# Layer 0 adjacency-tile copies moved from the Pool engine to the Activation engine, interleaved with the casts and PSUM evacuations; Pool loops regrouped

A Trainium2 kernel in raw Bass, reviewed for correctness before it was run.

## The reference

~~~python
import numpy as np
import jax
import jax.numpy as jnp
def _softmax(x, axis=-1):
    return jax.nn.softmax(x, axis=axis)
def _gelu(x):
    return jax.nn.gelu(x, approximate=True)
def _silu(x):
    return jax.nn.silu(x)
def _sigmoid(x):
    return jax.nn.sigmoid(x)
def _layernorm(x, axis=-1, eps=1e-05):
    m = jnp.mean(x, axis=axis, keepdims=True)
    v = jnp.var(x, axis=axis, keepdims=True)
    return (x - m) / jnp.sqrt(v + eps)
def _scatter_add(tgt, idx, src, axis=0):
    return tgt.at[idx].add(src)
def _segment_sum(src, seg, n):
    return jax.ops.segment_sum(src, seg, n)
kernel_name = 'mk_adj_resnorm_d4_adj_r2_ec2223'
def setup_inputs(seed: int=0):
    np.random.seed(seed)
    _w = jnp.asarray
    def _rec_inputs():
        import jax
        import jax.numpy as jnp
        _gk = jax.random.key(seed)
        x = -0.0002928 + 1 * jax.random.normal(jax.random.fold_in(_gk, 1), (3327, 256), jnp.float32)
        _a = jax.random.bernoulli(jax.random.fold_in(_gk, 2), 0.00480914, (3327, 3327))
        _af = _a.astype(jnp.float32)
        adj = _af
        return (x, adj)
    x, adj = _rec_inputs()
    def _L0_gnn_setup():
        import jax, jax.numpy as jnp
        import numpy as np
        N = 4096
        D_IN = 256
        HEADS = 8
        DPH = 256 // HEADS
        EDGE_P = 0.01
        key = jax.random.key(seed)
        k1, k2, k3 = jax.random.split(key, 3)
        H = jax.random.normal(k1, (N, D_IN), dtype=jnp.float32)
        adj = (jax.random.uniform(k2, (N, N)) < EDGE_P).astype(jnp.float32)
        limit = float(np.sqrt(6.0 / (D_IN + DPH)))
        W = jax.random.uniform(k3, (HEADS, D_IN, DPH), jnp.float32, -limit, limit)
        b = jnp.zeros((HEADS, DPH), jnp.float32)
        return {'H': H, 'adj': adj, 'W': W, 'b': b}
    _L0_gnn_all = _L0_gnn_setup()
    _L0_gnn_in = {k: v for k, v in _L0_gnn_all.items() if k in ('W', 'b')}
    del _L0_gnn_all
    def _L1_gnn_setup():
        import jax, jax.numpy as jnp
        import numpy as np
        N = 3072
        D_IN = 256
        D_OUT = 256
        DENSITY = 0.005
        key = jax.random.key(seed)
        ks = jax.random.split(key, 12)
        x = jax.random.normal(ks[0], (N, D_IN), dtype=jnp.float32)
        adj_a = (jax.random.uniform(ks[1], (N, N)) < DENSITY).astype(jnp.float32)
        adj_b = (jax.random.uniform(ks[2], (N, N)) < DENSITY).astype(jnp.float32)
        W_sa = jax.random.normal(ks[3], (D_IN, D_OUT), dtype=jnp.float32) * (1.414 / np.sqrt(D_IN + D_OUT))
        a_sa = jax.random.normal(ks[4], (1, 2 * D_OUT), dtype=jnp.float32) * (1.414 / np.sqrt(1 + 2 * D_OUT))
        stdv = 1.0 / np.sqrt(D_OUT)
        W_gcnb = jax.random.uniform(ks[5], (D_IN, D_OUT), minval=-stdv, maxval=stdv, dtype=jnp.float32)
        b_gcnb = jax.random.uniform(ks[6], (D_OUT,), minval=-stdv, maxval=stdv, dtype=jnp.float32)
        s = 1.0 / np.sqrt(2 * D_IN)
        Wa = jax.random.uniform(ks[7], (1, 2 * D_IN), minval=-s, maxval=s, dtype=jnp.float32)
        ba = jax.random.uniform(ks[8], (1,), minval=-s, maxval=s, dtype=jnp.float32)
        Wb = jax.random.uniform(ks[9], (1, 2 * D_IN), minval=-s, maxval=s, dtype=jnp.float32)
        bb = jax.random.uniform(ks[10], (1,), minval=-s, maxval=s, dtype=jnp.float32)
        return {'x': x, 'adj_a': adj_a, 'adj_b': adj_b, 'W_sa': W_sa, 'a_sa': a_sa, 'W_gcnb': W_gcnb, 'b_gcnb': b_gcnb, 'Wa': Wa, 'ba': ba, 'Wb': Wb, 'bb': bb}
    _L1_gnn_all = _L1_gnn_setup()
    _L1_gnn_in = {k: v for k, v in _L1_gnn_all.items() if k in ('W_sa', 'a_sa', 'W_gcnb', 'b_gcnb', 'Wa', 'ba', 'Wb', 'bb')}
    del _L1_gnn_all
    def _L2_gnn_setup():
        import jax, jax.numpy as jnp
        import numpy as np
        N = 4096
        F_IN = 256
        F_OUT = 256
        DENSITY = 0.01
        key = jax.random.key(seed)
        k_x, k_adj, k_w, k_b = jax.random.split(key, 4)
        input_features = jax.random.normal(k_x, (N, F_IN), dtype=jnp.float32)
        adj = (jax.random.uniform(k_adj, (N, N)) < DENSITY).astype(jnp.float32)
        idx = jnp.arange(N)
        adj = adj.at[idx, idx].set(1.0)
        W = jax.random.normal(k_w, (F_IN, F_OUT), dtype=jnp.float32) / np.sqrt(F_IN)
        b = jax.random.normal(k_b, (F_OUT,), dtype=jnp.float32) * 0.01
        return {'input_features': input_features, 'adj': adj, 'W': W, 'b': b}
    _L2_gnn_all = _L2_gnn_setup()
    _L2_gnn_in = {k: v for k, v in _L2_gnn_all.items() if k in ('W', 'b')}
    del _L2_gnn_all
    def _L3_gnn_setup():
        import jax, jax.numpy as jnp
        import numpy as np
        N, IN_F, OUT_F = (4096, 256, 256)
        HID = OUT_F // 2
        key = jax.random.key(seed)
        ks = jax.random.split(key, 6)
        x = jax.random.normal(ks[0], (N, IN_F), dtype=jnp.float32)
        adj = jax.random.uniform(ks[1], (N, N), dtype=jnp.float32)
        W1 = jax.random.normal(ks[2], (HID, IN_F), dtype=jnp.float32) * np.sqrt(2.0 / IN_F)
        b1 = jnp.zeros((HID,), dtype=jnp.float32)
        W2 = jax.random.normal(ks[3], (OUT_F, HID), dtype=jnp.float32) * np.sqrt(2.0 / HID)
        b2 = jnp.zeros((OUT_F,), dtype=jnp.float32)
        return {'x': x, 'adj': adj, 'W1': W1, 'b1': b1, 'W2': W2, 'b2': b2}
    _L3_gnn_all = _L3_gnn_setup()
    _L3_gnn_in = {k: v for k, v in _L3_gnn_all.items() if k in ('W1', 'b1', 'W2', 'b2')}
    del _L3_gnn_all
    return {'x': x, 'adj': adj, 'L0_gnn_W': _L0_gnn_in['W'], 'L0_gnn_b': _L0_gnn_in['b'], 'L1_gnn_W_sa': _L1_gnn_in['W_sa'], 'L1_gnn_a_sa': _L1_gnn_in['a_sa'], 'L1_gnn_W_gcnb': _L1_gnn_in['W_gcnb'], 'L1_gnn_b_gcnb': _L1_gnn_in['b_gcnb'], 'L1_gnn_Wa': _L1_gnn_in['Wa'], 'L1_gnn_ba': _L1_gnn_in['ba'], 'L1_gnn_Wb': _L1_gnn_in['Wb'], 'L1_gnn_bb': _L1_gnn_in['bb'], 'L2_gnn_W': _L2_gnn_in['W'], 'L2_gnn_b': _L2_gnn_in['b'], 'L3_gnn_W1': _L3_gnn_in['W1'], 'L3_gnn_b1': _L3_gnn_in['b1'], 'L3_gnn_W2': _L3_gnn_in['W2'], 'L3_gnn_b2': _L3_gnn_in['b2']}
def reference(x, adj, L0_gnn_W, L0_gnn_b, L1_gnn_W_sa, L1_gnn_a_sa, L1_gnn_W_gcnb, L1_gnn_b_gcnb, L1_gnn_Wa, L1_gnn_ba, L1_gnn_Wb, L1_gnn_bb, L2_gnn_W, L2_gnn_b, L3_gnn_W1, L3_gnn_b1, L3_gnn_W2, L3_gnn_b2):
    import jax
    import jax.numpy as jnp
    def _L0_gnn_ref(H, adj, W, b):
        import jax, jax.numpy as jnp
        import numpy as np
        N = 4096
        D_IN = 256
        HEADS = 8
        DPH = 256 // HEADS
        EDGE_P = 0.01
        H_ = jnp.einsum('nd,hde->hne', H, W)
        out = jnp.einsum('nm,hme->hne', adj, H_) + b[:, None, :]
        return jnp.transpose(out, (1, 0, 2)).reshape(H.shape[0], HEADS * DPH)
    def _L1_gnn_ref(x, adj_a, adj_b, W_sa, a_sa, W_gcnb, b_gcnb, Wa, ba, Wb, bb):
        import jax, jax.numpy as jnp
        import numpy as np
        N = 3072
        D_IN = 256
        D_OUT = 256
        DENSITY = 0.005
        type_sum_a = adj_a @ x
        type_sum_b = adj_b @ x
        attn_a = jax.nn.sigmoid(jnp.concatenate([type_sum_a, x], axis=1) @ Wa.T + ba)
        attn_b = jax.nn.sigmoid(jnp.concatenate([type_sum_b, x], axis=1) @ Wb.T + bb)
        h = x @ W_sa
        Hd = h.shape[1]
        s_left = h @ a_sa[0, :Hd]
        s_right = h @ a_sa[0, Hd:]
        scores = s_left[:, None] + s_right[None, :]
        e = jnp.where(adj_a != 0, jnp.exp(-jax.nn.leaky_relu(scores, 0.01)), 0.0)
        attn = e / (jnp.sum(e, axis=1, keepdims=True) + 1e-05)
        x_a = attn @ h
        x_b = adj_b @ (x @ W_gcnb) + b_gcnb
        return jax.nn.sigmoid(attn_a * x_a + attn_b * x_b)
    def _L2_gnn_ref(input_features, adj, W, b):
        import jax, jax.numpy as jnp
        import numpy as np
        N = 4096
        F_IN = 256
        F_OUT = 256
        DENSITY = 0.01
        A = (adj != 0).astype(input_features.dtype)
        hidden = input_features @ W + b
        deg = jnp.sum(A, axis=0)
        return A @ hidden / deg[:, None]
    def _L3_gnn_ref(x, adj, W1, b1, W2, b2):
        import jax, jax.numpy as jnp
        import numpy as np
        N, IN_F, OUT_F = (4096, 256, 256)
        HID = OUT_F // 2
        h = x @ W1.T + b1
        h = h @ W2.T + b2
        A = adj + jnp.eye(adj.shape[0], dtype=adj.dtype)
        rowsum = A.sum(axis=1)
        r_inv_sqrt = jnp.power(rowsum, -0.5)
        r_inv_sqrt = jnp.where(jnp.isinf(r_inv_sqrt), 0.0, r_inv_sqrt)
        A = r_inv_sqrt[:, None] * A * r_inv_sqrt[None, :]
        return A.astype(jnp.float32) @ h.astype(jnp.float32)
    x = _layernorm(x + _L0_gnn_ref(x, adj, L0_gnn_W, L0_gnn_b), axis=-1)
    x = _layernorm(x + _L1_gnn_ref(x, adj, adj, L1_gnn_W_sa, L1_gnn_a_sa, L1_gnn_W_gcnb, L1_gnn_b_gcnb, L1_gnn_Wa, L1_gnn_ba, L1_gnn_Wb, L1_gnn_bb), axis=-1)
    x = _layernorm(x + _L2_gnn_ref(x, adj, L2_gnn_W, L2_gnn_b), axis=-1)
    x = _layernorm(x + _L3_gnn_ref(x, adj, L3_gnn_W1, L3_gnn_b1, L3_gnn_W2, L3_gnn_b2), axis=-1)
    return x
_drawn_inputs = setup_inputs
def setup_inputs(seed=0):
    import zlib
    import numpy as np
    out = dict(_drawn_inputs(seed))
    spreads = {'L0_gnn_b': (0.0, 0.1), 'L3_gnn_b1': (0.0, 0.1), 'L3_gnn_b2': (0.0, 0.1)}
    factors = {'L1_gnn_a_sa': 3.586, 'L1_gnn_b_gcnb': 6.831, 'L1_gnn_Wa': 3.363, 'L2_gnn_b': 3.285}
    for name, (base, spread) in spreads.items():
        noise = np.random.default_rng([zlib.crc32(name.encode()), seed]).standard_normal(out[name].shape)
        drawn = base * np.exp(spread * noise) if base else spread * noise
        out[name] = jnp.asarray(drawn.astype(out[name].dtype))
    for name, factor in factors.items():
        out[name] = (out[name] * factor).astype(out[name].dtype)
    return out
~~~

## The kernel before

This version passed the check below.

Parts that the change does not touch are left out, as marked.

~~~python
import concourse.bass as bass
from concourse import mybir
from contextlib import ExitStack
def four_graph_layers(nc, x, adj, w0, b0, w_sa, a_sa, w_gcn, b_gcn, wa, ba, wb, bb, w2, b2,
                      w31, b31, w32, b32, out):
    F32, BF16, F16 = mybir.dt.float32, mybir.dt.bfloat16, mybir.dt.float16
    U8, I32 = mybir.dt.uint8, mybir.dt.int32
    ALU, ACT, AX = mybir.AluOpType, mybir.ActivationFunctionType, mybir.AxisListType
    P = 128
    N, D = x.shape
    NB = (N + P - 1) // P
    NP = NB * P
    TAIL = N - (NB - 1) * P
    TAIL_A = TAIL // 16 * 16
    Q = NB // 2
    PAIRS = (Q - 1) // 2
    WIDE, NARROW = 512, 256
    CH = NP // WIDE + 1
    HALVES = NP // NARROW
    HEADS, DPH = w0.shape[0], w0.shape[2]
    EPS = 1e-5
    XS = 2.0 ** 11
    US = 2.0 ** 10
    EXPONENT = 0x7F800000
# ... lines 25 to 32 left out
    with ctx:
        def sb(name, shape, dt):
            return ctx.enter_context(nc.sbuf_tensor(name, shape, dt))
        def sem(name):
            return ctx.enter_context(nc.semaphore(name))
        adj_t = sb("adj_t", [P, NB, NP], U8)
        x32 = sb("x32", [P, NB, D], F32)
        xs = sb("xs", [P, NB, 2, D], F16)
        zone = sb("zone", [P, 2 * NP * 2 * 2], BF16)
        raw = zone[:, 0:4 * NP].bitcast(F32).rearrange("p (s n) -> p s n", s=2)
        rawb = zone[:, 4 * NP:8 * NP].rearrange("p (s n) -> p s n", s=4)
        ds = zone[:, 0:4 * NP].bitcast(F16).rearrange("p (m t d) -> p m t d", m=NB, t=2)
        bs = zone[:, 4 * NP:8 * NP].bitcast(F16).rearrange("p (m t d) -> p m t d", m=NB, t=2)
        w02 = sb("w02", [P, 2, D], F32)
# ... lines 47 to 62 left out
        slb = sb("slb", [P, WIDE], F32)
        ring = sb("ring", [P, 2, 2, WIDE], BF16)
        m1u = sb("m1u", [P, 2, 2, WIDE], U8)
        t = sb("t", [P, 2, D], F32)
        columns = sb("columns", [P, 13, NB], F32)
        (rowsum, slc, nsr, dcol, bcol, q2, ccol, rcol, degb, r3, r3x, r3b, qcol) = (columns[:, i, :] for i in range(13))
        sxcol, onecol = ccol, rcol
        halfparts = sb("halfparts", [P, 3, NB, 2], F16)
# ... lines 71 to 73 left out
        def piece(*shape):
# ... lines 75 to 78 left out
            ap = little[:, taken[0] - size:taken[0]]
            return ap if len(shape) == 1 else ap.rearrange("p (a b) -> p a b", a=shape[0])
        vcol, kcol, mxc, bab, b31c = piece(4), piece(4), piece(4), piece(2), piece(1)
        st, mv, ve, rstd = piece(2, 6), piece(2, 2), piece(2), piece(2)
# ... lines 83 to 85 left out
        pairs = [ctx.enter_context(nc.psum_tensor(f"sum{i}", [P, 2, WIDE], F32)) for i in range(3)]
        prod = ctx.enter_context(nc.psum_tensor("prod", [P, WIDE], F32))
        small = ctx.enter_context(nc.psum_tensor("small", [P, WIDE], F32))
        turned = pairs[2][:, :, :].bitcast(BF16)
        PZ, PU2, PU1 = pairs[1], pairs[2], pairs[0]
        prodv = prod[:, :].rearrange("p (b d) -> p b d", b=2)
        t_asa = zt[:, 0, :]
# ... lines 93 to 97 left out
        x_loaded, w_loaded, w2_loaded, wx_loaded = sem("x_loaded"), sem("w_loaded"), sem("w2_loaded"), sem("wx_loaded")
        raw_loaded = [sem("raw_loaded0"), sem("raw_loaded1")]
        out_stored = sem("out_stored")
        const_made = sem("const_made")
        prep_dve, prep_pe, prep_read, prep_pool = sem("prep_dve"), sem("prep_pe"), sem("prep_read"), sem("prep_pool")
        cast_done, quad_done, adj_kept = sem("cast_done"), sem("quad_done"), sem("adj_kept")
        tile0, tile_z, tile_u2, tile_u1 = sem("tile0"), sem("tile_z"), sem("tile_u2"), sem("tile_u1")
        step_done = sem("step_done")
        zt_ready, u2_ready, ut_ready = sem("zt_ready"), sem("u2_ready"), sem("ut_ready")
        prod_done, aff_done, y_done, st_done, mv_done = (sem("prod_done"), sem("aff_done"), sem("y_done"),
# ... lines 108 to 120 left out
        block = ctx.enter_context(nc.Block())
        def wait(eng, s, value):
            if isinstance(value, int) and value <= 0:
                return
            eng.wait_ge(s, value)
        def wait_apart(eng, s, value):
            eng.wait_ge(s, value)
            eng.sem_inc(waits_apart, 1)
        def sweep(eng, step, spots):
            step(0, 0, False)
            j = 0
            while j < PAIRS:
                if j in spots:
                    spots[j]()
                k = j + 1
                while k < PAIRS - 1 and k not in spots:
                    k += 1
                if k - j > 1:
                    with eng.Fori(j, k) as r:
                        step(2 * r + 1, 1, False)
                        step(2 * r + 2, 0, False)
                else:
                    step(2 * j + 1, 1, False)
                    step(2 * j + 2, 0, j == PAIRS - 1)
                j = k
        def chunks(eng, body):
            body(0, 0, WIDE)
            with eng.Fori(0, 2) as i:
                body(2 * i + 1, 1, WIDE)
                body(2 * i + 2, 0, WIDE)
            body(5, 1, WIDE)
            body(6, 0, NARROW)
        def first(c):
            return isinstance(c, int) and c == 0
        @block.sync
        def _(sp):
# ... lines 157 to 159 left out
            sp.dma_start(x32[TAIL_A:TAIL, NB - 1, :], x[(NB - 1) * P + TAIL_A:N, :]).then_inc(x_loaded, 16)
            sp.dma_start(raw[:, 0, 0:N], adj[0:P, :]).then_inc(raw_loaded[0], 16)
            sp.dma_start(raw[:, 1, 0:N], adj[P:2 * P, :]).then_inc(raw_loaded[1], 16)
            with sp.Fori(1, HALVES - 1) as h:
                for s in range(2):
                    sp.wait_ge(cast_done, 2 * h - 1 + s)
                    sp.dma_start(raw[:, s, 0:N], adj[bass.ds((2 * h + s) * P, P), :]).then_inc(raw_loaded[s], 16)
            sp.wait_ge(cast_done, NB - 3)
            sp.dma_start(raw[:, 0, 0:N], adj[(NB - 2) * P:(NB - 1) * P, :]).then_inc(raw_loaded[0], 16)
            sp.wait_ge(cast_done, NB - 2)
            sp.dma_start(raw[0:TAIL_A, 1, 0:N], adj[(NB - 1) * P:(NB - 1) * P + TAIL_A, :]).then_inc(raw_loaded[1], 16)
            sp.dma_start(raw[TAIL_A:TAIL, 1, 0:N], adj[(NB - 1) * P + TAIL_A:N, :]).then_inc(raw_loaded[1], 16)
            sp.wait_ge(y_done, NB)
            sp.dma_start(w02[:, :, :], w2.rearrange("(k p) o -> p k o", p=P)).then_inc(w2_loaded, 16)
            sp.dma_start(bias02[:, :], b2.partition_broadcast(P)).then_inc(w2_loaded, 16)
            sp.wait_ge(dot_done, 2 * NB)
            sp.dma_start(vrow[:, 0, :], wa[0, D:2 * D].partition_broadcast(P)).then_inc(wx_loaded, 16)
            sp.dma_start(vrow[:, 1, :], wb[0, D:2 * D].partition_broadcast(P)).then_inc(wx_loaded, 16)
            with sp.Fori(0, CH - 1) as c:
                sp.wait_ge(x_done, 3 * NB + 4 * c + 4)
                sp.dma_start(out[bass.ds(c * WIDE, WIDE), :].rearrange("(b p) d -> p b d", p=P),
                             x32[:, bass.ds(4 * c, 4), :]).then_inc(out_stored, 16)
            sp.wait_ge(x_done, 4 * NB)
            sp.dma_start(out[(NB - 2) * P:(NB - 1) * P, :], x32[:, NB - 2, :]).then_inc(out_stored, 16)
            sp.dma_start(out[(NB - 1) * P:(NB - 1) * P + TAIL_A, :], x32[0:TAIL_A, NB - 1, :]).then_inc(out_stored, 16)
            sp.dma_start(out[(NB - 1) * P + TAIL_A:N, :], x32[TAIL_A:TAIL, NB - 1, :]).then_inc(out_stored, 16)
            sp.wait_ge(out_stored, 16 * (CH + 2))
        @block.gpsimd
        def _(pool):
            g = nc.gpsimd
            g.memset(x32[:, NB - 1, :], 0.0).then_inc(const_made, 1)
            g.memset(raw[:, :, N:NP], 0.0).then_inc(const_made, 1)
            g.memset(idf[:, :], 0.0).then_inc(const_made, 1)
            g.memset(pad[:, :], 0.0).then_inc(const_made, 1)
            pool.wait_ge(const_made, 4)
            g.affine_select(out=idf[:, :], in_=idf[:, :], compare_op=ALU.not_equal, fill=1.0, base=0,
                            pattern=[[-1, P]], channel_multiplier=1).then_inc(const_made, 1)
            g.affine_select(out=pad[:, :], in_=pad[:, :], compare_op=ALU.not_equal, fill=1.0, base=-N,
                            pattern=[[P, NB]], channel_multiplier=1).then_inc(const_made, 1)
            g.memset(ones[:, :], 1.0).then_inc(const_made, 1)
            g.memset(onesb[:, :], 1.0).then_inc(const_made, 1)
            g.memset(mhalf[:, :], -0.5).then_inc(const_made, 1)
            g.memset(half[:, :], 0.5).then_inc(const_made, 1)
            g.memset(eps[:, :], EPS).then_inc(const_made, 1)
            g.memset(onecol[:, :], 1.0).then_inc(const_made, 1)
            pool.wait_ge(const_made, 6)
            g.tensor_copy(idb[:, :], idf[:, :]).then_inc(const_made, 1)
            pool.wait_ge(const_made, 13)
            pool.wait_ge(prep_dve, 14)
            g.tensor_tensor(out=kcol[:, 1:2], in0=kcol[:, 0:1], in1=half[:, :], op=ALU.pow).then_inc(prep_pool, 1)
            pool.wait_ge(prep_dve, 15)
            g.partition_all_reduce(mxc[:, 1:2], mxc[:, 0:1], P, bass.bass_isa.ReduceOp.max).then_inc(prep_pool, 1)
            def inverse_deviation(pair):
                pool.wait_ge(mv_done, 2 * pair + 2)
                g.tensor_tensor(out=ve[:, :], in0=mv[:, :, 1], in1=eps[:, :], op=ALU.add).then_inc(ve_done, 1)
                pool.wait_ge(ve_done, pair + 1)
                g.tensor_tensor(out=rstd[:, :], in0=ve[:, :], in1=mhalf[:, 0:2], op=ALU.pow).then_inc(rstd_done, 1)
            def layer0(h, hp):
                def step(q, qp, last):
                    wait(pool, adj_kept, Q * h + q + 1)
                    wait(pool, step_done, Q * h + q - 1)
                    g.tensor_copy(ring[:, (hp + qp) % 2, :, 0:NARROW],
                                  adj_t[:, bass.ds(2 * q, 2), bass.ds(h * NARROW, NARROW)]).then_inc(tile0, 1)
                spots = {1: lambda: None}
                if not first(h):
                    spots = {3: lambda: inverse_deviation(h - 1)}
                sweep(pool, step, spots)
            layer0(0, 0)
            with pool.Fori(0, (HALVES - 1) // 2) as i:
                layer0(2 * i + 1, 1)
                layer0(2 * i + 2, 0)
            pool.wait_ge(cast_done, NB)
            n = [0]
            def column(ins):
                n[0] += 1
                ins.then_inc(cols_pool, 1)
                pool.wait_ge(cols_pool, n[0])
            column(g.tensor_scalar(r3, rowsum, 1.0, None, ALU.add))
            column(g.tensor_scalar(r3b, r3, 1e-30, None, ALU.max))
            column(g.tensor_tensor(out=r3x, in0=r3b, in1=mhalf[:, :], op=ALU.pow))
            column(g.tensor_scalar(r3b, r3, 0.0, None, ALU.is_gt))
            column(g.tensor_tensor(out=r3, in0=r3x, in1=r3b, op=ALU.mult))
            column(g.tensor_scalar(r3x, r3, US, None, ALU.mult))
            column(g.tensor_copy(rpart[:, :, 0], r3x))
            column(g.tensor_tensor(out=rpart[:, :, 1], in0=r3x, in1=rpart[:, :, 0], op=ALU.subtract))
            column(g.tensor_scalar(r3x, r3, XS, None, ALU.mult))
            column(g.tensor_scalar(r3b, r3, 1.0 / XS, None, ALU.mult))
            with pool.Fori(HALVES - 1, 4 * HALVES) as pair:
                inverse_deviation(pair)
        @block.scalar
        def _(act):
            a = nc.scalar
            for k in range(2):
                act.dma_start(w02[:, k, :].rearrange("p (h e) -> p h e", h=HEADS),
                              w0[:, k * P:(k + 1) * P, :].rearrange("h p e -> p h e")).then_inc(w_loaded, 16)
            act.dma_start(wsa[:, :, :], w_sa.rearrange("(k p) o -> p k o", p=P)).then_inc(w_loaded, 16)
            act.dma_start(t_asa, a_sa[0, :].partition_broadcast(P)).then_inc(w_loaded, 16)
            act.dma_start(t_w31, w31).then_inc(w_loaded, 16)
            act.dma_start(t_w32, w32.rearrange("(k p) h -> p k h", p=P)).then_inc(w_loaded, 16)
            act.dma_start(b31c[:, :], b31.rearrange("(p o) -> p o", o=1)).then_inc(w_loaded, 16)
            act.dma_start(bias02[:, :], b0.rearrange("h e -> (h e)").partition_broadcast(P)).then_inc(w_loaded, 16)
            act.dma_start(bias3[:, :], b32.partition_broadcast(P)).then_inc(w_loaded, 16)
            act.dma_start(biasg[:, :], b_gcn.partition_broadcast(P)).then_inc(w_loaded, 16)
            act.dma_start(wg[:, :, :], w_gcn.rearrange("(k p) o -> p k o", p=P)).then_inc(w_loaded, 16)
            act.dma_start(bab[:, 0:1], ba.partition_broadcast(P)).then_inc(w_loaded, 16)
            act.dma_start(bab[:, 1:2], bb.partition_broadcast(P)).then_inc(w_loaded, 16)
            for k in range(2):
                act.dma_start(wgate[:, k, 0:1], wa[0, k * P:(k + 1) * P].rearrange("(p o) -> p o", o=1)).then_inc(w_loaded, 16)
                act.dma_start(wgate[:, k, 1:2], wb[0, k * P:(k + 1) * P].rearrange("(p o) -> p o", o=1)).then_inc(w_loaded, 16)
            def cast(h, hp, last=False):
                for s in range(2):
                    more = 16 if last and s == 1 else 0
                    act.wait_ge(raw_loaded[s], 16 * (h + 1) + more)
                    wait(act, quad_done, Q * (h - 1))
                    a.activation(rawb[:, 2 * hp + s, :], raw[:, s, :], ACT.Copy,
                                 accum_out=rowsum[:, bass.ds(2 * h + s, 1)]).then_inc(cast_done, 1)
            def take_zt(source, sweeps, products, width):
                act.wait_ge(step_done, Q * sweeps)
                wait(act, prod_done, products)
                a.activation(zt[:, :, 0:width], source[:, :, 0:width], ACT.Copy).then_inc(zt_ready, 1)
            cast(0, 0)
            cast(1, 1)
            act.wait_ge(prep_read, 1)
            cast(2, 0)
            take_zt(pairs[0], 1, 0, NARROW)
            with act.Fori(0, (HALVES - 5) // 2) as i:
                for hp in (1, 0):
                    h = 2 * i + 2 - hp
                    cast(h + 2, hp)
                    take_zt(pairs[hp], h + 1, 2 * h, NARROW)
            cast(HALVES - 2, 1)
            take_zt(pairs[1], HALVES - 3, 2 * (HALVES - 4), NARROW)
            cast(HALVES - 1, 0, last=True)
            take_zt(pairs[0], HALVES - 2, 2 * (HALVES - 3), NARROW)
            take_zt(pairs[1], HALVES - 1, 2 * (HALVES - 2), NARROW)
            def adj_tiles(sw, sp_, zi, c, width, spots):
                def step(q, qp, last):
                    act.wait_ge(step_done, Q * sw + q - 1)
                    a.activation(ring[:, (sp_ + qp) % 2, :, 0:width],
                                 adj_t[:, bass.ds(2 * q, 2), bass.ds(c * WIDE, width)], ACT.Copy).then_inc(tile_z, 1)
                sweep(act, step, spots)
            def r_row(c):
                act.wait_ge(m1u_made, Q * (c + 1))
                a.activation(slb[:, :], slb[:, :], ACT.Exp, scale=-0.99, bias=kcol[:, 2:3]).then_inc(rrow_made, 1)
            def tanh_gates(c):
                act.wait_ge(gate_pre, c + 1)
                a.activation(gate[:, :, :], gate[:, :, :], ACT.Tanh, scale=0.5).then_inc(gate_tanh, 1)
            def tanh_block(blk, b):
                act.wait_ge(p1c, blk + 2)
                a.activation(t[:, b % 2, :], t[:, b % 2, :], ACT.Tanh, scale=0.5).then_inc(th_done, 1)
            def column_factors():
                act.wait_ge(cols_dve, 3)
                act.wait_ge(prep_dve, 21)
                a.activation(dcol[:, :], nsr[:, :], ACT.Exp, scale=0.01, bias=kcol[:, 2:3]).then_inc(cols_act, 1)
                a.activation(ccol[:, :], slc[:, :], ACT.Exp, scale=-0.01, bias=kcol[:, 3:4]).then_inc(cols_act, 1)
                a.activation(rcol[:, :], slc[:, :], ACT.Exp, scale=-0.99, bias=kcol[:, 2:3]).then_inc(cols_act, 1)
                a.activation(bcol[:, :], nsr[:, :], ACT.Exp).then_inc(cols_act, 1)
            def layer1(c, cp, width):
                sw = SW1 + 3 * c
                if first(c):
                    spots = {0: lambda: take_zt(pairs[0], SW1, 2 * (HALVES - 1), NARROW), 4: column_factors}
                else:
                    spots = {0: lambda: r_row(c - 1), 1: lambda: tanh_gates(c - 1)}
                    for b in range(4):
                        spots[b + 2] = lambda b=b: tanh_block(4 * (c - 1) + b, b)
                adj_tiles(sw, (1 + cp) % 2, None, c, width, spots)
                take_zt(PZ, sw + 1, NB + 4 * c, width)
                def take_u2():
                    act.wait_ge(step_done, Q * (sw + 2))
                    act.wait_ge(prod_done, NB + 4 * c)
                    act.wait_ge(slb_spread, c + 1)
                    a.activation(ut[:, :, 0:width], PU2[:, :, 0:width], ACT.Copy).then_inc(u2_ready, 1)
                def step(q, qp, last):
                    act.wait_ge(m1u_made, Q * c + q + 1)
                    act.wait_ge(step_done, Q * (sw + 2) + q - 1)
                    slot = (1 + cp + qp) % 2
                    for mi in range(2):
                        ins = a.activation(ring[:, slot, mi, 0:width], m1u[:, slot, mi, 0:width], ACT.Copy,
                                           scale=q2[:, bass.ds(2 * q + mi, 1)])
                    ins.then_inc(tile_u1, 1)
                if first(c):
                    act.wait_ge(cols_dve, 5)
                sweep(act, step, {1: take_u2})
            chunks(act, layer1)
            def layer2(c, cp, width):
                if first(c):
                    spots = {0: lambda: r_row(CH - 1), 1: lambda: tanh_gates(CH - 1),
                             2: lambda: tanh_block(4 * (CH - 1), 0), 3: lambda: tanh_block(4 * (CH - 1) + 1, 1)}
                else:
                    spots = {0: lambda: take_zt(pairs[cp], SW2 + c, 2 * NB + 4 * (c - 1), WIDE)}
                adj_tiles(SW2 + c, (SW2 + cp) % 2, None, c, width, spots)
            chunks(act, layer2)
            def layer3(c, cp, width):
                if first(c):
                    spots = {0: lambda: take_zt(pairs[1], SW3, 2 * NB + 4 * (CH - 1), NARROW)}
                else:
                    spots = {0: lambda: take_zt(pairs[1 - cp], SW3 + c, 3 * NB + 4 * (c - 1), WIDE)}
                adj_tiles(SW3 + c, (SW3 + cp) % 2, None, c, width, spots)
            chunks(act, layer3)
            take_zt(pairs[0], SW3 + CH, 3 * NB + 4 * (CH - 1), NARROW)
        @block.tensor
        def _(pe):
# ... lines 362 to 364 left out
            for i in range(4):
                mm(prod[:, i * P:(i + 1) * P], ones[:, :], t_diag[:, i * P:(i + 1) * P], start=True, stop=True)
            pe.wait_ge(w_loaded, 16 * 17)
            for k in range(2):
                ins = nc.tensor.transpose(pairs[0][:, 0, k * P:(k + 1) * P], t_w32[:, k, :], idf[:, :])
            ins.then_inc(prep_pe, 1)
            pe.wait_ge(prep_dve, 10)
            for k in range(2):
                mm(pairs[0][:, 1, k * D:(k + 1) * D], t_w31[:, k * P:(k + 1) * P], t_w32t, start=True, stop=True)
            mm(pairs[1][:, 0, 0:D], t_b31, t_w32t, start=True, stop=True).then_inc(prep_pe, 1)
            pe.wait_ge(prep_read, 1)
            def quads(h, q, qp, hp, last_rows=P):
                bank = (hp + qp) % 2
                wait(pe, adj_kept, Q * h + q - 1)
                for j in range(2):
                    rows = last_rows if j == 1 else P
                    for mi in range(2):
                        blockm = rawb[:, 2 * hp + j, bass.ds((2 * q + mi) * P, P)]
                        nc.tensor.transpose(turned[:, bank, mi * NARROW + j * P:mi * NARROW + (j + 1) * P], blockm, idb[:, :])
                        ins = mm(small[:, bass.ds(2 * q + mi, 1)], rawb[0:rows, 2 * hp + j, bass.ds((2 * q + mi) * P, P)],
                                 onesb[0:rows, :], start=(first(h) and first(q) and j == 0 and mi == 0),
                                 stop=False, skip_group_check=True)
                ins.then_inc(quad_done, 1)
            def sum_step(bank, parts, q, slot, width, is_first, is_last, extra=None):
                for mi in range(2):
                    if extra:
                        extra(q, slot, mi, is_first and mi == 0)
                    for f in range(2):
                        for part in range(2):
                            ins = mm(bank[:, f, 0:width], parts[:, 2 * q + mi, part, f * P:(f + 1) * P],
                                     ring[:, slot, mi, 0:width], start=(is_first and mi == 0 and part == 0),
                                     stop=(is_last and mi == 1 and part == 1), skip_group_check=True)
                ins.then_inc(step_done, 1)
            def products(blk, zt_count, b0, w):
                pe.wait_ge(zt_ready, zt_count)
                wait(pe, y_done, blk)
                for b in range(2):
                    for k in range(2):
                        ins = mm(prodv[:, b, :], zt[:, k, (b0 + b) * P:(b0 + b + 1) * P], w[:, k, :],
                                 start=(k == 0), stop=(k == 1))
                    ins.then_inc(prod_done, 1)
            pe.wait_ge(cast_done, 2)
            def step0(q, qp, last):
                quads(0, q, qp, 0)
            sweep(pe, step0, {1: lambda: None})
            def layer0(h, hp, more=True, last_rows=P):
                if more:
                    pe.wait_ge(cast_done, 2 * h + 4)
                wait(pe, zt_ready, h - 1)
                if first(h):
                    pe.wait_ge(xs_ready, 1)
                def step(q, qp, last):
                    if more:
                        quads(h + 1, q, qp, 1 - hp, last_rows)
                    pe.wait_ge(tile0, Q * h + q + 1)
                    sum_step(pairs[hp], xs, q, (hp + qp) % 2, NARROW, first(q), last)
                spots = {} if first(h) else {1: lambda: products(2 * (h - 1), h, 0, w02)}
                sweep(pe, step, spots)
            layer0(0, 0)
            layer0(1, 1)
            layer0(2, 0)
            with pe.Fori(1, (HALVES - 3) // 2) as i:
                layer0(2 * i + 1, 1)
                layer0(2 * i + 2, 0)
            layer0(HALVES - 2, 1, last_rows=TAIL)
            layer0(HALVES - 1, 0, more=False)
            def attention_products(blk, b):
                pe.wait_ge(p1c, blk + 1)
# ... lines 433 to 436 left out
            def gates_and_first(c, nblocks):
                pe.wait_ge(zt_ready, ZT1 + c + 1)
                for b in range(nblocks):
                    for k in range(2):
                        ins = mm(small[:, 16 + 2 * b:18 + 2 * b], zt[:, k, b * P:(b + 1) * P], wgate[:, k, :],
                                 start=False, stop=False, skip_group_check=True)
                ins.then_inc(gates_done, 1)
                pe.wait_ge(ut_ready, c + 1)
                attention_products(4 * c, 0)
            def layer1(c, cp, width):
# ... lines 447 to 449 left out
                def spread():
                    pe.wait_ge(diag_made, c + 1)
                    wait(pe, u2_ready, c)
                    for b in range(nb):
                        ins = mm(PU2[:, 0, b * P:(b + 1) * P], ones[:, :], t_diag[:, b * P:(b + 1) * P], start=True, stop=True)
                    ins.then_inc(slb_spread, 1)
                if first(c):
                    pe.wait_ge(zt_ready, ZT1 - 1)
                    pe.wait_ge(adj_kept, Q * HALVES)
                    spots = {1: lambda: products(NB - 2, ZT1, 0, w02), 5: spread}
                else:
                    spots = {1: lambda: gates_and_first(c - 1, 4), 5: spread}
                    for b in range(1, 4):
                        spots[b + 1] = lambda b=b: attention_products(4 * (c - 1) + b, b)
                def zstep(q, qp, last):
                    if first(c):
                        pe.wait_ge(xs_ready, q + 2)
                    pe.wait_ge(tile_z, Q * c + q + 1)
                    sum_step(PZ, xs, q, (p + qp) % 2, width, first(q), last)
                sweep(pe, zstep, spots)
                def weights(cols, parts):
                    def extra(q, slot, mi, start):
# ... lines 472 to 480 left out
                else:
                    pe.wait_ge(small_read, c)
                def u2step(q, qp, last):
                    if first(c):
                        pe.wait_ge(ds_ready, q + 1)
# ... lines 486 to 490 left out
                else:
                    pe.wait_ge(ut_ready, c)
                def u1step(q, qp, last):
                    if first(c):
                        pe.wait_ge(bs_ready, q + 1)
# ... lines 496 to 499 left out
            def layer2(c, cp, width):
# ... lines 501 to 504 left out
                else:
# ... lines 506 to 508 left out
                    pe.wait_ge(zt_ready, ZT2 + c - 1)
                def step(q, qp, last):
                    if first(c):
                        pe.wait_ge(xs_ready, Q + q + 2)
# ... lines 513 to 520 left out
            def layer3(c, cp, width):
# ... lines 522 to 545 left out
                spots[5] = own
                def step(q, qp, last):
                    if first(c):
                        pe.wait_ge(xs_ready, 2 * Q + q + 2)
# ... lines 550 to 555 left out
        def _(dve):
# ... lines 557 to 598 left out
            prep(v.tensor_scalar(sxcol[:, :], onecol[:, :], mxc[:, 2:3], None, ALU.mult))
            def keep(h, q, qp, hp):
                dve.wait_ge(quad_done, Q * h + q + 1)
                v.tensor_copy(adj_t[:, bass.ds(2 * q, 2), bass.ds(h * NARROW, NARROW)],
                              turned[:, (hp + qp) % 2, 0:WIDE].rearrange("p (m n) -> p m n", m=2)).then_inc(adj_kept, 1)
            def normalise(blk, n, pair):
                for b in range(2):
                    wait_apart(dve, y_done, blk + b + 1)
                    v.bn_stats(st[:, b, :], x32[:, n + b, :]).then_inc(st_done, 1)
                for b in range(2):
                    wait_apart(dve, st_done, blk + b + 1)
                    v.bn_aggr(mv[:, b, :], st[:, b, :]).then_inc(mv_done, 1)
                dve.wait_ge(rstd_done, pair + 1)
                for b in range(2):
                    v.tensor_scalar(x32[:, n + b, :], x32[:, n + b, :], mv[:, b, 0:1], rstd[:, b:b + 1],
                                    ALU.subtract, ALU.mult).then_inc(x_done, 1)
            def finish(blk, n, pair, bias, col_a, col_b, affs=None):
                affs = blk if affs is None else affs
                dve.wait_ge(prod_done, blk + 2)
# ... lines 618 to 625 left out
            def finish0(h):
                finish(2 * h, 2 * h, h, bias02[:, :], onecol, sxcol)
                for b in range(2):
                    dve.wait_ge(x_done, 2 * h + b + 1)
                    for side, (sign, col) in enumerate(((1.0, slc), (-1.0, nsr))):
                        if b == 1:
                            dve.wait_ge(dot_done, 4 * h + side + 1)
                        v.scalar_tensor_tensor(out=t[:, side, :], in0=x32[:, 2 * h + b, :], scalar=sign,
                                               in1=vrow[:, side, :], op0=ALU.mult, op1=ALU.mult,
                                               accum_out=col[:, bass.ds(2 * h + b, 1)]).then_inc(dot_done, 1)
            def keep0(q, qp, last):
                keep(0, q, qp, 0)
            sweep(dve, keep0, {})
            def layer0(h, hp):
                def step(q, qp, last):
                    keep(h + 1, q, qp, 1 - hp)
                spots = {} if first(h) else {2: lambda: finish0(h - 1)}
# ... lines 643 to 647 left out
            layer0(HALVES - 2, 1)
            dve.wait_ge(quad_done, Q * HALVES)
            v.tensor_copy(degb[:, :], small[:, 0:NB]).then_inc(deg_read, 1)
            finish0(HALVES - 2)
# ... lines 652 to 668 left out
            with dve.Fori(0, Q - 1) as q:
                dve.wait_ge(step_done, Q * (SW1 - 1) + q + 1)
                parts(xs, q, 0, XS)
            finish0(HALVES - 1)
            dve.wait_ge(step_done, Q * SW1)
            parts(xs, Q - 1, 0, XS)
            ncols = [0]
# ... lines 676 to 698 left out
            NCOL = 9
            def attention_columns(c, nblocks):
# ... lines 701 to 705 left out
                for b in range(nblocks):
                    for side in range(2):
                        if b > 0:
                            dve.wait_ge(xab_dots, 8 * c + 2 * b + side - 1)
                        v.scalar_tensor_tensor(out=t[:, side, :], in0=x32[:, 4 * c + b, :], scalar=1.0,
                                               in1=vrow[:, side, :], op0=ALU.mult, op1=ALU.mult,
                                               accum_out=xab[:, b, side:side + 1]).then_inc(xab_dots, 1)
                dve.wait_ge(xab_dots, 8 * c + 2 * nblocks)
                link(v.tensor_tensor(xab[:, :, :], xab[:, :, :], bab[:, :].unsqueeze(1).broadcast_to([P, 4, 2]), ALU.add))
# ... lines 715 to 757 left out
            def layer1(c, cp, width):
# ... lines 759 to 772 left out
                def mask(dest, mi, q, op):
                    return v.scalar_tensor_tensor(out=dest, in0=slb[:, 0:width], scalar=nsr[:, bass.ds(2 * q + mi, 1)],
                                                  in1=adj_t[:, 2 * q + mi, bass.ds(c * WIDE, width)], op0=op, op1=ALU.mult)
                def u2step(q, qp, last):
                    if first(c):
                        scaled_parts(ds, dcol, q, dhi_done, 0, ds_ready)
                    dve.wait_ge(step_done, Q * (sw + 1) + q - 1)
                    for mi in range(2):
                        ins = mask(ring[:, (1 + p + qp) % 2, mi, 0:width], mi, q, ALU.is_le)
                    ins.then_inc(tile_u2, 1)
                sweep(dve, u2step, {})
                def u1step(q, qp, last):
                    if first(c):
                        scaled_parts(bs, bcol, q, bhi_done, 0, bs_ready)
# ... lines 787 to 792 left out
                dve.wait_ge(rrow_made, c + 1)
                dve.wait_ge(step_done, Q * (sw + 3))
                for f in range(2):
                    v.tensor_tensor(PU1[:, f, 0:width], PU1[:, f, 0:width], slb[:, 0:width], ALU.mult).then_inc(ru_done, 1)
# ... lines 797 to 804 left out
            dve.wait_ge(x_done, 2 * NB - 2)
            dve.wait_ge(step_done, Q * (SW2 - 2))
            with dve.Fori(0, Q - 1) as q:
                parts(xs, q, Q, XS)
# ... lines 809 to 823 left out
            with dve.Fori(0, Q - 1) as q:
                dve.wait_ge(step_done, Q * (SW3 - 1) + q + 1)
                scaled_parts(xs, r3x, q, hi_done, 2 * Q, xs_ready)
            finish(3 * NB - 2, NB - 2, 3 * HALVES - 1, bias02[:, :], rowsum, degb, 2 * NB - 2)
            dve.wait_ge(x_done, 3 * NB)
            dve.wait_ge(step_done, Q * SW3)
            scaled_parts(xs, r3x, Q - 1, hi_done, 2 * Q, xs_ready)
            def q_column(c, cp, nblocks):
                dve.wait_ge(step_done, Q * (SW3 + c + 1))
                qsum = (small[:, 0:2 * nblocks], PU2[:, 0, 0:2 * nblocks])[cp]
                v.tensor_copy(qs_sb[:, 0:2 * nblocks], qsum).then_inc(q_read, 1)
                dve.wait_ge(q_read, c + 2)
                qv = qs_sb[:, 0:2 * nblocks].rearrange("p (b s) -> p b s", s=2)
                v.tensor_tensor(qcol[:, bass.ds(4 * c, nblocks)], qv[:, :, 0], qv[:, :, 1], ALU.add).then_inc(q_col, 1)
                dve.wait_ge(q_col, CH + c + 1)
            with dve.Fori(0, 3) as i:
# ... lines 840 to 844 left out
_INS = ['x', 'adj', 'L0_gnn_W', 'L0_gnn_b', 'L1_gnn_W_sa', 'L1_gnn_a_sa', 'L1_gnn_W_gcnb', 'L1_gnn_b_gcnb',
        'L1_gnn_Wa', 'L1_gnn_ba', 'L1_gnn_Wb', 'L1_gnn_bb', 'L2_gnn_W', 'L2_gnn_b',
        'L3_gnn_W1', 'L3_gnn_b1', 'L3_gnn_W2', 'L3_gnn_b2']
def kernel(**inputs):
# ... lines 849 to 854 left out
    for name in _INS:
        a = _np.ascontiguousarray(inputs[name])
        arrays[f"in_{name}_dram"] = a
        args.append(nc.dram_tensor(f"in_{name}_dram", a.shape, _mybir.dt.from_np(a.dtype), kind="ExternalInput").ap())
    shape = tuple(inputs['x'].shape)
    args.append(nc.dram_tensor("out_0_dram", shape, _mybir.dt.float32, kind="ExternalOutput").ap())
# ... lines 861 to 864 left out
~~~

## The change

The uint8-to-bf16 copies that feed layer 0's aggregation matmuls leave the Pool engine and run on the Activation engine, as the later layers already do through `adj_tiles`. Each layer 0 sweep on the Activation engine now makes 13 ring tiles. Between them it evacuates the previous half-chunk's sum and casts the two row blocks needed two half-chunks ahead. After its setup work, Pool keeps only the inverse deviations and the row-sum columns, so it answers the normalisation sooner.

~~~diff
--- before.py
+++ after.py
@@ -213,22 +213,10 @@
                 pool.wait_ge(mv_done, 2 * pair + 2)
                 g.tensor_tensor(out=ve[:, :], in0=mv[:, :, 1], in1=eps[:, :], op=ALU.add).then_inc(ve_done, 1)
                 pool.wait_ge(ve_done, pair + 1)
                 g.tensor_tensor(out=rstd[:, :], in0=ve[:, :], in1=mhalf[:, 0:2], op=ALU.pow).then_inc(rstd_done, 1)
-            def layer0(h, hp):
-                def step(q, qp, last):
-                    wait(pool, adj_kept, Q * h + q + 1)
-                    wait(pool, step_done, Q * h + q - 1)
-                    g.tensor_copy(ring[:, (hp + qp) % 2, :, 0:NARROW],
-                                  adj_t[:, bass.ds(2 * q, 2), bass.ds(h * NARROW, NARROW)]).then_inc(tile0, 1)
-                spots = {1: lambda: None}
-                if not first(h):
-                    spots = {3: lambda: inverse_deviation(h - 1)}
-                sweep(pool, step, spots)
-            layer0(0, 0)
-            with pool.Fori(0, (HALVES - 1) // 2) as i:
-                layer0(2 * i + 1, 1)
-                layer0(2 * i + 2, 0)
+            with pool.Fori(0, HALVES - 2) as pair:
+                inverse_deviation(pair)
             pool.wait_ge(cast_done, NB)
             n = [0]
             def column(ins):
                 n[0] += 1
@@ -243,9 +231,9 @@
             column(g.tensor_copy(rpart[:, :, 0], r3x))
             column(g.tensor_tensor(out=rpart[:, :, 1], in0=r3x, in1=rpart[:, :, 0], op=ALU.subtract))
             column(g.tensor_scalar(r3x, r3, XS, None, ALU.mult))
             column(g.tensor_scalar(r3b, r3, 1.0 / XS, None, ALU.mult))
-            with pool.Fori(HALVES - 1, 4 * HALVES) as pair:
+            with pool.Fori(HALVES - 2, 4 * HALVES) as pair:
                 inverse_deviation(pair)
         @block.scalar
         def _(act):
             a = nc.scalar
@@ -265,34 +253,44 @@
             act.dma_start(bab[:, 1:2], bb.partition_broadcast(P)).then_inc(w_loaded, 16)
             for k in range(2):
                 act.dma_start(wgate[:, k, 0:1], wa[0, k * P:(k + 1) * P].rearrange("(p o) -> p o", o=1)).then_inc(w_loaded, 16)
                 act.dma_start(wgate[:, k, 1:2], wb[0, k * P:(k + 1) * P].rearrange("(p o) -> p o", o=1)).then_inc(w_loaded, 16)
-            def cast(h, hp, last=False):
-                for s in range(2):
-                    more = 16 if last and s == 1 else 0
-                    act.wait_ge(raw_loaded[s], 16 * (h + 1) + more)
-                    wait(act, quad_done, Q * (h - 1))
-                    a.activation(rawb[:, 2 * hp + s, :], raw[:, s, :], ACT.Copy,
-                                 accum_out=rowsum[:, bass.ds(2 * h + s, 1)]).then_inc(cast_done, 1)
+            def cast(h, hp, s, more=0):
+                act.wait_ge(raw_loaded[s], 16 * (h + 1) + more)
+                wait(act, quad_done, Q * (h - 1))
+                a.activation(rawb[:, 2 * hp + s, :], raw[:, s, :], ACT.Copy,
+                             accum_out=rowsum[:, bass.ds(2 * h + s, 1)]).then_inc(cast_done, 1)
             def take_zt(source, sweeps, products, width):
                 act.wait_ge(step_done, Q * sweeps)
                 wait(act, prod_done, products)
                 a.activation(zt[:, :, 0:width], source[:, :, 0:width], ACT.Copy).then_inc(zt_ready, 1)
-            cast(0, 0)
-            cast(1, 1)
+            def layer0(h, hp, casts=True, more=0):
+                def step(q, qp, last):
+                    wait(act, adj_kept, Q * h + q + 1)
+                    wait(act, step_done, Q * h + q - 1)
+                    a.activation(ring[:, (hp + qp) % 2, :, 0:NARROW],
+                                 adj_t[:, bass.ds(2 * q, 2), bass.ds(h * NARROW, NARROW)], ACT.Copy).then_inc(tile0, 1)
+                spots = {1: lambda: None}
+                if not first(h):
+                    spots = {0: lambda: take_zt(pairs[1 - hp], h, 2 * (h - 1), NARROW)}
+                if casts:
+                    spots[2] = lambda: cast(h + 2, hp, 0)
+                    spots[4] = lambda: cast(h + 2, hp, 1, more)
+                sweep(act, step, spots)
+            for h in range(2):
+                for s in range(2):
+                    cast(h, h, s)
+            layer0(0, 0)
             act.wait_ge(prep_read, 1)
-            cast(2, 0)
-            take_zt(pairs[0], 1, 0, NARROW)
-            with act.Fori(0, (HALVES - 5) // 2) as i:
-                for hp in (1, 0):
-                    h = 2 * i + 2 - hp
-                    cast(h + 2, hp)
-                    take_zt(pairs[hp], h + 1, 2 * h, NARROW)
-            cast(HALVES - 2, 1)
-            take_zt(pairs[1], HALVES - 3, 2 * (HALVES - 4), NARROW)
-            cast(HALVES - 1, 0, last=True)
-            take_zt(pairs[0], HALVES - 2, 2 * (HALVES - 3), NARROW)
-            take_zt(pairs[1], HALVES - 1, 2 * (HALVES - 2), NARROW)
+            layer0(1, 1)
+            layer0(2, 0)
+            with act.Fori(1, (HALVES - 3) // 2) as i:
+                layer0(2 * i + 1, 1)
+                layer0(2 * i + 2, 0)
+            layer0(HALVES - 4, 1)
+            layer0(HALVES - 3, 0, more=16)
+            layer0(HALVES - 2, 1, casts=False)
+            layer0(HALVES - 1, 0, casts=False)
             def adj_tiles(sw, sp_, zi, c, width, spots):
                 def step(q, qp, last):
                     act.wait_ge(step_done, Q * sw + q - 1)
                     a.activation(ring[:, (sp_ + qp) % 2, :, 0:width],
~~~

## The check

The check is the build for the chip, then a run in the instruction-level simulator with its race detector on. The run must end, and the outputs must be finite and agree with the reference within bounds. The ways it can end:

A. it passes
B. a data race: two accesses to the same memory (SBUF, PSUM or DRAM) that nothing orders, a PSUM bank conflict among them
C. a semaphore race: a wait that different increments can meet, or an increment or clear that is not ordered with a wait and can change what the wait sees
D. deadlock or hang: instructions wait on each other for ever, whether the build finds the cycle, the simulator stops, or the run times out
E. NaN or inf turns up in an output or on the way
F. wrong values: finite, but they differ from the reference by more than the check allows
G. a read of memory that was never written or still holds another tile's data, or an access out of bounds
H. the build refuses the kernel: no space, an operand or instruction that the hardware rules do not allow, or a check of the builder such as low-precision accumulation
I. the chip stops the program with an error

## The review, before the run

Constants: N=3327, NB=26, NP=3328, Q=13, PAIRS=6, HALVES=13, TAIL=127, TAIL_A=112. `Fori` excludes its upper bound: SP's `Fori(1, HALVES - 1)` leaves h=12 to the explicit tail loads, and PE's `Fori(1, (HALVES - 3) // 2)` leaves 11 and 12 to the two calls after it.

**Ring slots, correct trips.** Tile g=13h+q goes to slot (h+q)%2, and ACT waits `step_done >= g-1`, so tile g-2 has been consumed. `adj_kept >= g+1` orders the DVE write of `adj_t` before the read. Safe.

**Cast and quads.** `cast(h + 2, hp, s)` reuses the `rawb` slot of h and waits `quad_done >= 13(h+1)`. Those transposes run in PE's `layer0(h-1)`, whose tiles ACT has already made. There is no cycle. PE's `cast_done >= 2h+4` is met in ACT's `layer0(h-1)`.

**PSUM and zt.** In `layer0(h)`, `take_zt(pairs[1 - hp], h, 2 * (h - 1), NARROW)` reads the sum of h-1 while PE fills `pairs[hp]`. The `prod_done` bound matches the old one. Safe. `prep_read` is awaited before the first zt write.

**Pool.** Pairs 0..10, then the columns, then 11..51. `finish0(10)` needs pair 10, which precedes `wait_ge(cast_done, NB)`. DVE waits on `x_done` in `finish0` before the next statistics, so `rstd` and `mv` reuse stays ordered. No deadlock here.

**Sweep grouping.** Spots {0,2,4} give Fori(0,2), Fori(2,4), then two single pairs, which makes 13 steps. Copy from uint8 to bf16 is already used by `adj_tiles`.

**ACT's outer loop: least trusted.** After `layer0(0)`, `(1)`, `(2)` comes `act.Fori(1, (HALVES - 3) // 2)`, which is Fori(1,5), i=1..4. It runs h=3..10. The code then calls `layer0(HALVES - 4, 1)`, `layer0(HALVES - 3, 0, more=16)`, `layer0(HALVES - 2, ...)` and `layer0(HALVES - 1, ...)`, which are 9, 10, 11 and 12. Half-chunks 9 and 10 therefore run twice. The bound was right for PE, which has only two calls after the loop; ACT has four and needs `(HALVES - 5) // 2`. ACT makes 15·13=195 tiles against PE's 169.

The first damage comes inside the loop, at i=4, h=10. `spots[4]` calls `cast(12, 0, 1, 0)`, without the extra 16. The wait is `raw_loaded[1] >= 208`. Twelve earlier loads give 192. The last row block arrives by two DMAs, `raw[0:TAIL_A, 1, 0:N]` and `raw[TAIL_A:TAIL, 1, 0:N]`, each adding 16 to the same semaphore, for 224. No wait separates them, so either increment, or a mix, can meet 208. The Trainium skill's page "DMA: Bandwidth & Descriptors" gives this case: two DMAs in flight on one semaphore make an intermediate value say nothing about which data landed. The old code waited for 224. The activation's read of `raw[:, 1, :]` is then also unordered with at least one of the DMAs, so a detector could name the data race instead.

If that is not reported, the repeated `layer0(9, 1)` fails next. Its first tile writes ring slot 1 after waiting only `step_done >= 116`. ACT has last seen 141, while PE's step 11 of h=10, which reads slot 1, needs 142. Its `take_zt(pairs[0], 9, 16, ...)` waits `step_done >= 117` and reads `pairs[0]` while PE may still accumulate h=10 there. Its `cast` overwrites `rawb` and `rowsum` from the wrong raw rows. `tile0` 144..169 would then label columns of 9 and 10 as 11 and 12, giving wrong values even without a detector.

The wait on 208 comes before its read and before any duplicated tile, so the semaphore race is the likelier first report.

A 2%, B 38%, C 50%, D 4%, E 1%, F 4%, G 1%, H 0%, I 0%.

Forecast: C

## The result

The version failed with a semaphore race.

~~~text
SemaphoreRace: Activation (I-811) waits for semaphore $105 raw_loaded1 >= 208, which can be met by SP (I-90) (incremented it to 208) and also by SP (I-91) (incremented it to 224): on hardware the wait may pass after either.
~~~

## The repair

A later version passed the same check. Against the failing version:

~~~diff
--- before.py
+++ after.py
@@ -277,19 +277,19 @@
                     spots[4] = lambda: cast(h + 2, hp, 1, more)
                 sweep(act, step, spots)
             for h in range(2):
                 for s in range(2):
                     cast(h, h, s)
             layer0(0, 0)
             act.wait_ge(prep_read, 1)
             layer0(1, 1)
             layer0(2, 0)
-            with act.Fori(1, (HALVES - 3) // 2) as i:
+            with act.Fori(1, (HALVES - 5) // 2) as i:
                 layer0(2 * i + 1, 1)
                 layer0(2 * i + 2, 0)
             layer0(HALVES - 4, 1)
             layer0(HALVES - 3, 0, more=16)
             layer0(HALVES - 2, 1, casts=False)
             layer0(HALVES - 1, 0, casts=False)
             def adj_tiles(sw, sp_, zi, c, width, spots):
                 def step(q, qp, last):
                     act.wait_ge(step_done, Q * sw + q - 1)
~~~

## Why

**The fault.** The loop `with act.Fori(1, (HALVES - 3) // 2) as i:` in the Activation engine's layer 0 runs one trip too many for the four calls that follow it.

With N = 3327, NB is 26 and HALVES is 13, so the bound is 5 and i takes 1 to 4. The body calls `layer0(2 * i + 1, 1)` and `layer0(2 * i + 2, 0)`, so the loop covers half-chunks 3 to 10. The calls after it begin with `layer0(HALVES - 4, 1)`, which is 9, and `layer0(HALVES - 3, 0, more=16)`, which is 10. Half-chunks 9 and 10 are therefore issued twice.

The TensorE program has the same bound, but only `layer0(HALVES - 2, 1, last_rows=TAIL)` and `layer0(HALVES - 1, 0, more=False)` follow its loop. There the bound is right.

**How the message comes about.** Count the increments of `raw_loaded[1]` on SP. There is one initial load, then 11 trips of `sp.Fori(1, HALVES - 1)`, each adding 16, for a total of 192. The last row block has 127 rows and arrives by two DMAs, `raw[0:TAIL_A, 1, 0:N]` and `raw[TAIL_A:TAIL, 1, 0:N]`. These take the count to 208 and 224, and no wait stands between them. They match I-90 and I-91 in the message.

Now count the waits. `cast(h + 2, hp, 1, more)` waits for `16 * (h + 3) + more`. The value 208 needs h = 10 with `more` = 0. Only the loop's second call on its last trip gives that: i = 4, h = 10. The first explicit call after the loop waits for 192, and the second, with `more=16`, waits for 224. So I-811 is the wait of the cast made by the loop body's second call, which lacks the extra 16.

Both tail DMAs can already be in flight at that wait. SP issues them after `cast_done` reaches NB - 2 = 24, and the cast of block 23 brings the count to 24 on the same trip, at h = 9. Each DMA adds 16 in parts, so 208 can be made up of the first DMA's increments or of a mix with the second's. The wait does not show that rows 0 to 126 have all landed.

**The repair.** The one changed line sets the bound to `(HALVES - 5) // 2`, which is 4. Then i takes 1 to 3, the loop covers 3 to 8, and the four calls cover 9 to 12 once each. The cast of the last block is now made only by `layer0(HALVES - 3, 0, more=16)`. It waits for 224, the sum of every increment, so only both DMAs together can meet it.

This is a cure. It also removes the 26 surplus ring tiles: 15 sweeps of 13 tiles become 13 sweeps, matching the 169 that TensorE takes. Nothing else differs between the failing and the passing version, so the Pool regrouping, the `spots` placement and the new ring copies on the Activation engine were not at fault.

**Not settled.** The run names only the race. The effects of the repeated sweeps follow from the code but no run shows them: early overwriting of ring slots and `rawb`, a second evacuation of `pairs[0]`, and `tile0` counts that label the wrong columns. Adding 16 to the loop's last cast alone would leave the repeated sweeps in place (not run).

## On a chip

It would do harm on a chip. The Trainium skill's page "DMA: Bandwidth & Descriptors" reports that when two DMAs in flight share a semaphore, a wait on an intermediate count can pass while data is still stale, so the cast could read rows of block 23, which that slot of `raw` held before. By the code alone, the repeated half-chunks would also feed wrong tiles to TensorE even if that wait happened to hold (not run).

## The review in hindsight

The review named both the cause and the letter. The deciding step was to list the trips of the Activation loop beside the calls after it: "Half-chunks 9 and 10 therefore run twice." It then compared this with TensorE's loop, which has the same bound but only two calls after it, and gave the bound `(HALVES - 5) // 2` that the repair uses.

The second sound step was to carry the surplus trip into the semaphore count. It found that `cast(12, 0, 1, 0)` waits for 208 while 192 comes from earlier loads and two tail DMAs add 16 each. Those are the numbers in the message.

Placing this wait before its own read and before the duplicated tiles gave the right first report; the run shows nothing after it. The 38% left on a data race reflected a real doubt, since the same read is also unordered with a DMA; the argument that the wait precedes the read already favoured the semaphore race.

## What to carry to other kernels

When a loop is split into a rolled part and explicit calls, list the trip indices of both parts and check that together they cover each index once; do this separately for each engine, since the number of calls after the loop can differ. When a last transfer is split over two DMAs on one semaphore, the wait must ask for the earlier total plus both increments, so find every call that can reach that block and check that each one carries the extra count. A wait value that falls between two unordered DMA increments is a race even if the data usually lands in time.
